# A change to a kernel

A Trainium2 kernel in raw Bass. Each change is traced through the code before it is run; then its result is given, and at the end why.

## The inputs

From the reference program:

~~~python
kernel_name = 'mk_cond_seq_d1_seqx_r4_e78fef'
_drawn_inputs = setup_inputs
def setup_inputs(seed: int=0):
    np.random.seed(seed)
    _w = jnp.asarray
    def _rec_inputs():
        import jax
        import jax.numpy as jnp
        _rk = jax.random.key(seed)
        x = -0.0002928 + 1 * jax.random.normal(jax.random.fold_in(_rk, 1), (32, 64, 256), jnp.float32)
        _lenS = 64 - jax.random.randint(jax.random.fold_in(_rk, 7), (32,), 0, max(1, 64 // 4) + 1, jnp.int32)
        _lenS2 = 64 - jax.random.randint(jax.random.fold_in(_rk, 8), (32,), 0, max(1, 64 // 4) + 1, jnp.int32)
        itok_B_0_7 = jax.random.randint(jax.random.fold_in(_rk, 11), (32,), 0, 8, jnp.int32)
        return (x, itok_B_0_7)
    x, itok_B_0_7 = _rec_inputs()
    def _L0_cond_setup():
        import jax, jax.numpy as jnp
        import numpy as np
        E, H, I = (8, 256, 1024)
        B, S = (4, 256)
        LN_EPS = 1e-12
        key = jax.random.key(seed)
        ks = jax.random.split(key, 8)
        x = jax.random.normal(ks[0], (B, S, H), dtype=jnp.float32)
        expert_idx = jax.random.randint(ks[1], (B,), 0, E, dtype=jnp.int64)
        Wi = jax.random.normal(ks[2], (E, H, I), dtype=jnp.float32) * 0.02
        bi = jnp.zeros((E, I), dtype=jnp.float32)
        Wo = jax.random.normal(ks[3], (E, I, H), dtype=jnp.float32) * 0.02
        bo = jnp.zeros((E, H), dtype=jnp.float32)
        gamma = jnp.ones((E, H), dtype=jnp.float32)
        beta = jnp.zeros((E, H), dtype=jnp.float32)
        return {'input_tensor': x, 'expert_idx': expert_idx, 'Wi': Wi, 'bi': bi, 'Wo': Wo, 'bo': bo, 'gamma': gamma, 'beta': beta}
    _L0_cond_all = _L0_cond_setup()
    _L0_cond_in = {k: v for k, v in _L0_cond_all.items() if k in ('Wi', 'bi', 'Wo', 'bo', 'gamma', 'beta')}
    del _L0_cond_all
    return {'x': x, 'itok_B_0_7': itok_B_0_7, 'L0_cond_Wi': _L0_cond_in['Wi'], 'L0_cond_bi': _L0_cond_in['bi'], 'L0_cond_Wo': _L0_cond_in['Wo'], 'L0_cond_bo': _L0_cond_in['bo'], 'L0_cond_gamma': _L0_cond_in['gamma'], 'L0_cond_beta': _L0_cond_in['beta']}
def setup_inputs(seed=0):
    import zlib
    import numpy as np
    out = dict(_drawn_inputs(seed))
    spreads = {'L0_cond_bi': (0.0, 0.1),
     'L0_cond_bo': (0.0, 0.1),
     'L0_cond_gamma': (1.0, 0.2),
     'L0_cond_beta': (0.0, 0.1)}
    factors = {}
    for name, (base, spread) in spreads.items():
        noise = np.random.default_rng([zlib.crc32(name.encode()), seed]).standard_normal(out[name].shape)
        drawn = base * np.exp(spread * noise) if base else spread * noise
        out[name] = jnp.asarray(drawn.astype(out[name].dtype))
    for name, factor in factors.items():
        out[name] = (out[name] * factor).astype(out[name].dtype)
    return out
~~~

## The kernel

This version passes the check below.

~~~python
from contextlib import ExitStack
import concourse.bass as bass
from concourse import mybir
FP32 = mybir.dt.float32
FP32R = mybir.dt.float32r
I32 = mybir.dt.int32
ALU = mybir.AluOpType
ACT = mybir.ActivationFunctionType
P = 128
LN_EPS = 1e-12
RAW_BANKS = ()
def expert_ffn(nc, xr, xt, idx, wi, wo, par, out):
    B = idx.shape[0]
    S, H = xr.shape[1:]
    E = wi.shape[0]
    IC = wo.shape[2] // H
    HC = H // P
    QUAD = 4
    N = QUAD * S
    MIN_BLOCKS = E
    MAX_BLOCKS = E + (B - 1) // QUAD
    SLOTS = QUAD * MAX_BLOCKS
    FIRST = QUAD * E
    LATER = SLOTS - FIRST
    ROWS = B + SLOTS
    BANKS = IC // 2
    SPLIT = [q for q in range(BANKS) if q not in RAW_BANKS]
    NS = len(SPLIT)
    SPLIT_CHUNKS = 2 * NS
    assert SPLIT == list(range(NS)) and NS >= 2
    WO_PIECES = [(0, IC // 2), (IC // 2, SPLIT_CHUNKS)]
    WARM_UP = (5, 4, 5)
    PIECE = 2048
    WI_RING, WO_RING, PAR_RING, XT_RING, X_RING = 3, 3, 4, 3, 6
    T_EXPERT, T_BLOCKS = SLOTS, SLOTS + MAX_BLOCKS - E
    T_ALL = T_BLOCKS + 1
    FAR = 1024.0
    ctx = ExitStack()
    with ctx:
        def sb(name, shape, dt=FP32):
            return ctx.enter_context(nc.sbuf_tensor(name, shape, dt))
        def pb(name, shape, dt=FP32):
            return ctx.enter_context(nc.psum_tensor(name, shape, dt))
        def sem(name):
            return ctx.enter_context(nc.semaphore(name))
        wi_in = sb("wi_in", [P, WI_RING, IC, HC, P])
        wi_hi = sb("wi_hi", [P, 2, IC, HC, P], FP32R)
        wi_lo = sb("wi_lo", [P, 2, IC, HC, P], FP32R)
        wo_in = sb("wo_in", [P, WO_RING, IC, H])
        wo_r = sb("wo_r", [P, 2, SPLIT_CHUNKS, 2, H], FP32R)
        params = sb("params", [P, PAR_RING, 3 * H + IC])
        xT_in = sb("xT_in", [P, XT_RING, QUAD, HC, S])
        xT_r = sb("xT_r", [P, 2, HC, 2, N], FP32R)
        xs = sb("xs", [P, X_RING, 2, H])
        h_hi = sb("h_hi", [P, 2, SPLIT_CHUNKS, N], FP32R)
        h_lo = sb("h_lo", [P, 2, SPLIT_CHUNKS, N], FP32R)
        h_raw = sb("h_raw", [P, 2, max(1, IC - SPLIT_CHUNKS), N])
        r = sb("r", [P, 2, H])
        centred = sb("centred", [P, 2, H])
        stats = sb("stats", [P, 2, 6])
        meanvar = sb("meanvar", [P, 2, 2])
        total = sb("total", [P, 2])
        less_mean = sb("less_mean", [P, 2])
        squares = sb("squares", [P, H])
        deviation = sb("deviation", [P, 2])
        var_eps = sb("var_eps", [P, 2])
        minus_half = sb("minus_half", [P, 1])
        first_bias = sb("first_bias", [P, 3, IC])
        rstd = sb("rstd", [P, 2])
        warm = sb("warm", [P, P])
        gelu_of_any = sb("gelu_of_any", [P, 1])
        idx_i = sb("idx_i", [B, B + 1], I32)
        key = sb("key", [B, B + 1])
        same = sb("same", [B, B])
        after = sb("after", [B, B])
        before = sb("before", [B, B])
        ones = sb("ones", [B, P])
        rank = sb("rank", [B, 1])
        mine = sb("mine", [B, E, QUAD])
        placed = sb("placed", [B, SLOTS])
        fours = sb("fours", [B, MAX_BLOCKS - E])
        is_lead = sb("is_lead", [B, MAX_BLOCKS - E])
        lead = sb("lead", [B, 1])
        not_later = sb("not_later", [B, 1])
        shift = sb("shift", [B, 1])
        slot_of = sb("slot_of", [B, 1])
        leads_block = sb("leads_block", [B, MAX_BLOCKS - E])
        expert_iota = sb("expert_iota", [B, E, QUAD])
        place_iota = sb("place_iota", [B, E, QUAD])
        slot_iota = sb("slot_iota", [B, LATER])
        sample_less = sb("sample_less", [B, SLOTS])
        table_base = sb("table_base", [1, T_ALL])
        table = sb("table", [1, T_ALL], I32)
        row_base = sb("row_base", [P, SLOTS // 2])
        row_of = sb("row_of", [P, SLOTS // 2], I32)
        preact = pb("preact", [P, BANKS, 512])
        sums_ps = pb("sums_ps", [P, 2, 2, 512])
        tab_ps, later_ps = sums_ps[:, 1, 0, :], sums_ps[:, 1, 1, :]
        idx_loaded = sem("idx_loaded")
        wi_loaded = [sem(f"wi_loaded{i}") for i in range(WI_RING)]
        first_wi_loaded = [[sem(f"first_wi_loaded{t}_{i}") for i in range(2)] for t in range(2)]
        first_wo_loaded = [sem(f"first_wo_loaded{i}") for i in range(2)]
        first_bias_loaded = sem("first_bias_loaded")
        wo_loaded = [sem(f"wo_loaded{i}") for i in range(WO_RING)]
        par_loaded = [sem(f"par_loaded{i}") for i in range(PAR_RING)]
        xT_loaded = [sem(f"xT_loaded{i}") for i in range(XT_RING)]
        x_loaded = [sem(f"x_loaded{i}") for i in range(X_RING)]
        stored = [sem(f"stored{i}") for i in range(X_RING)]
        const_step = sem("const_step")
        fills_done = sem("fills_done")
        sort_step = sem("sort_step")
        ranked = sem("ranked")
        permuted = sem("permuted")
        samples_ready = sem("samples_ready")
        table_ready = sem("table_ready")
        spread = sem("spread")
        rows_ready = sem("rows_ready")
        wi_hi_done = sem("wi_hi_done")
        wi_lo_done = sem("wi_lo_done")
        wo_hi_done = sem("wo_hi_done")
        wo_lo_done = [sem(f"wo_lo_done{i}") for i in range(2)]
        x_hi_done = sem("x_hi_done")
        x_ready = sem("x_ready")
        preact_ready = sem("preact_ready")
        gelu_done = sem("gelu_done")
        h_hi_done = sem("h_hi_done")
        h_lo_done = sem("h_lo_done")
        sums_part = sem("sums_part")
        xs_ready = sem("xs_ready")
        sums_taken = sem("sums_taken")
        stats_done = sem("stats_done")
        mean_done = sem("mean_done")
        deviation_done = sem("deviation_done")
        var_ready = sem("var_ready")
        rstd_ready = sem("rstd_ready")
        centred_done = sem("centred_done")
        y_ready = sem("y_ready")
        block = ctx.enter_context(nc.Block())
        def wi_half(piece):
            return piece * IC // 2, (piece + 1) * IC // 2
        def wi_piece(t, piece):
            a, b = wi_half(piece)
            return (2, b) if t == 0 and piece == 0 else (a, b)
        def wi_count(t, piece):
            return 2 * t + piece + 1
        def flat(tile, i, chunks):
            return tile[:, i, chunks[0]:chunks[1], :, :].rearrange("p c k n -> p (c k n)")
        def loads_of(t, ring):
            return 16 * (t // ring + 1)
        def entry(eng, at, hi, lo=0):
            return eng.value_load(table[0:1, at:at + 1], min_val=lo, max_val=hi)
        def samples(eng, t):
            at = QUAD * t
            return nc.values_load_multi_w_load_instructions(
                table[0:1, at:at + QUAD], engines=[eng.engine], min_val=0, max_val=ROWS - 1,
                skip_runtime_bounds_check_because="the sort places rows 0 to ROWS - 1")[1]
        def expert(eng, t):
            if t < E:
                return t
            at = T_EXPERT + t - E
            return nc.values_load(table[0:1, at:at + 1], engines=[eng.engine], min_val=0, max_val=E - 1,
                                  skip_runtime_bounds_check_because="the sort places experts 0 to E - 1")
        def row(which, t):
            return params[:, t % PAR_RING, which * H:(which + 1) * H]
        def x_got(t):
            return xT_in[:, t % XT_RING, :, :, :].rearrange("p j k s -> p k j s")
        def x_part(t, part):
            return xT_r[:, t % 2, :, part, :].rearrange("p k (j s) -> p k j s", j=QUAD)
        def slot(t, j):
            return xs[(j % 2) * S:(j % 2 + 1) * S, t % X_RING, j // 2, :]
        def load_first_wi(eng, t, i):
            half = IC // 2 * HC * P
            eng.dma_start(flat(wi_in, t, wi_half(i)), wi[t, :, i * half:(i + 1) * half],
                          max_dma_last_dim=PIECE).then_inc(first_wi_loaded[t][i], 16)
        def load_wi(eng, t, e):
            if t == WI_RING:
                eng.wait_ge(preact_ready, 1)
            if t >= WI_RING:
                eng.wait_ge(wi_lo_done, wi_count(t - WI_RING, 1))
            eng.dma_start(flat(wi_in, t % WI_RING, (0, IC)),
                          wi[bass.ds(e, 1), :, :].rearrange("o p f -> (o p) f"), max_dma_last_dim=PIECE).then_inc(wi_loaded[t % WI_RING], 16)
        def load_wo(eng, t, e):
            if t >= WO_RING:
                for piece in range(2):
                    eng.wait_ge(wo_lo_done[piece], t - WO_RING + 1)
                if RAW_BANKS:
                    eng.wait_ge(sums_part, 4 * (t - WO_RING) + 4)
            eng.dma_start(wo_in[:, t % WO_RING, :, :].rearrange("p c h -> p (c h)"),
                          wo[bass.ds(e, 1), :, :].rearrange("o p f -> (o p) f"), max_dma_last_dim=PIECE).then_inc(wo_loaded[t % WO_RING], 16)
        def load_params(eng, t, e):
            if t >= PAR_RING:
                eng.wait_ge(y_ready, 2 * (t - PAR_RING) + 2)
            eng.dma_start(params[:, t % PAR_RING, :],
                          par[bass.ds(e, 1), :, :].rearrange("o p f -> (o p) f"), max_dma_last_dim=PIECE).then_inc(par_loaded[t % PAR_RING], 16)
        def load_xT(eng, t, slots=range(QUAD)):
            if t == XT_RING:
                eng.wait_ge(preact_ready, 1)
            if t >= XT_RING:
                eng.wait_ge(x_ready, t - XT_RING + 1)
            rows = samples(eng, t)
            for j in slots:
                eng.dma_start(xT_in[:, t % XT_RING, j, :, :].rearrange("p k s -> p (k s)"),
                              xt[bass.ds(rows[j], 1), :, :].rearrange("o p f -> (o p) f")).then_inc(
                                  xT_loaded[t % XT_RING], 16)
        def rows_of(t, tile):
            return bass.IndirectOffsetOnAxis(ap=row_of[:, 2 * t + tile:2 * t + tile + 1], axis=0)
        def load_x(pool, t):
            if t >= X_RING:
                pool.wait_ge(stored[t % X_RING], 4 * loads_of(t - X_RING, X_RING))
            for tile in range(2):
                pool.indirect_dma_start(xs[:, t % X_RING, tile, :], None, xr.rearrange("o s h -> (o s) h"),
                                        rows_of(t, tile)).then_inc(x_loaded[t % X_RING], 16)
        def store(eng, t, slots):
            rows = samples(eng, t)
            for j in slots:
                eng.wait_ge(y_ready, 2 * t + j // 2 + 1)
                eng.dma_start(out[bass.ds(rows[j], 1), :, :].rearrange("o s h -> (o s) h"), slot(t, j)).then_inc(
                    stored[t % X_RING], 16)
        def from_block(eng, n, t, iteration, end, jump_first=False):
            if t == MAX_BLOCKS:
                end(t)
            elif t == MIN_BLOCKS or jump_first:
                with eng.If(n > t):
                    iteration(t, t + 1)
                    from_block(eng, n, t + 1, iteration, end, jump_first)
                    eng.nop()
                with eng.Else():
                    end(t)
                    eng.nop()
            else:
                with eng.If(n < t + 1):
                    end(t)
                    eng.nop()
                with eng.Else():
                    iteration(t, t + 1)
                    from_block(eng, n, t + 1, iteration, end, jump_first)
                    eng.nop()
        def with_next(eng, n, t, iteration, end):
            if t + 1 == MAX_BLOCKS:
                iteration(t, False)
                end(t + 1)
            elif t + 1 == MIN_BLOCKS:
                with eng.If(n > t + 1):
                    iteration(t, True)
                    with_next(eng, n, t + 1, iteration, end)
                    eng.nop()
                with eng.Else():
                    iteration(t, False)
                    end(t + 1)
                    eng.nop()
            else:
                with eng.If(n < t + 2):
                    iteration(t, False)
                    end(t + 1)
                    eng.nop()
                with eng.Else():
                    iteration(t, True)
                    with_next(eng, n, t + 1, iteration, end)
                    eng.nop()
        @block.sync
        def _(sp):
            sp.wait_ge(idx_loaded, 16)
            sp.dma_start(first_bias[:, :, :], par[0:3, :, 3 * H:3 * H + IC].rearrange("e p c -> p e c")).then_inc(first_bias_loaded, 16)
            sp.wait_ge(samples_ready, 1)
            load_xT(sp, 0, (0, 1))
            load_xT(sp, 1)
            sp.wait_ge(first_wo_loaded[0], 16)
            load_first_wi(sp, 1, 1)
            load_wi(sp, 2, 2)
            load_xT(sp, 2)
            load_wo(sp, 1, 1)
            load_wi(sp, 3, 3)
            load_xT(sp, 3)
            load_params(sp, 0, 0)
            load_wo(sp, 2, 2)
            for t in range(1, 4):
                load_params(sp, t, t)
            load_wo(sp, 3, 3)
            def iteration(t, ahead):
                if ahead:
                    e = expert(sp, t + 2)
                    load_wi(sp, t + 2, e)
                    load_xT(sp, t + 2)
                    load_wo(sp, t + 2, e)
                store(sp, t - 2, (0, 1, 2, 3) if t == 2 else (2, 3))
                if ahead:
                    load_params(sp, t + 2, e)
                store(sp, t - 1, (0, 1))
            def end(t):
                iteration(t - 2, False)
                iteration(t - 1, False)
                store(sp, t - 2, (2, 3))
                store(sp, t - 1, (0, 1, 2))
                for i in range(X_RING):
                    sp.wait_ge(stored[i], 4 * 16 * len(range(i, t, X_RING)))
            sp.wait_ge(table_ready, 1)
            n = entry(sp, T_BLOCKS, MAX_BLOCKS, MIN_BLOCKS)
            for t in range(2, MIN_BLOCKS - 2):
                iteration(t, True)
            from_block(sp, n, MIN_BLOCKS, lambda t, _: iteration(t - 2, True), end, jump_first=True)
        @block.gpsimd
        def _(pool):
            def iota(tile, pattern, base, channel_multiplier=0):
                nc.gpsimd.iota(tile, pattern, base=base, channel_multiplier=channel_multiplier,
                               allow_small_or_imprecise_dtypes=True).then_inc(const_step, 1)
            pool.wait_ge(fills_done, 1)
            nc.gpsimd.affine_select(out=before[:, :], in_=ones[:, 0:B], compare_op=ALU.is_gt, fill=0.0, base=0,
                                    pattern=[[-1, B]], channel_multiplier=1).then_inc(const_step, 1)
            iota(expert_iota[:, :, :], [[1, E], [0, QUAD]], 0)
            iota(sample_less[:, :], [[-1, SLOTS]], -B, 1)
            iota(place_iota[:, :, :], [[0, E], [1, QUAD]], 0)
            iota(table_base[:, 0:SLOTS], [[1, SLOTS]], B)
            iota(fours[:, :], [[QUAD, MAX_BLOCKS - E]], QUAD)
            iota(slot_iota[:, :], [[1, LATER]], FIRST)
            pool.wait_ge(const_step, 7)
            for half in range(2):
                iota(row_base[half * S:(half + 1) * S, :], [[2 * S, SLOTS // 2]], (B + half) * S, 1)
            def residual(t):
                pool.wait_ge(x_loaded[t % X_RING], 2 * loads_of(t, X_RING))
                pool.wait_ge(par_loaded[t % PAR_RING], loads_of(t, PAR_RING))
                for tile in range(2):
                    nc.gpsimd.tensor_tensor(xs[:, t % X_RING, tile, :], xs[:, t % X_RING, tile, :], row(0, t),
                                            ALU.add).then_inc(xs_ready, 1)
            def root(t, tile, last=False):
                at = 2 * t + tile + 1
                if not last:
                    pool.wait_ge(deviation_done, at)
                    nc.gpsimd.tensor_scalar(var_eps[:, tile:tile + 1], deviation[:, tile:tile + 1], 1.0 / H, LN_EPS,
                                            ALU.mult, ALU.add).then_inc(var_ready, 1)
                pool.wait_ge(var_ready, at)
                nc.gpsimd.tensor_tensor(rstd[:, tile:tile + 1], var_eps[:, tile:tile + 1], minus_half[:, :],
                                        ALU.pow).then_inc(rstd_ready, 1)
            def iteration(t, ahead, has=True):
                if t == 2:
                    root(0, 0)
                if t >= 2:
                    root(t - 2, 1)
                if has:
                    residual(t)
                if t >= 2:
                    root(t - 1, 0)
                if ahead:
                    load_x(pool, t + 2)
            def end(t):
                iteration(t - 2, False)
                iteration(t - 1, False)
                iteration(t, False, has=False)
                root(t - 1, 1, last=True)
            pool.wait_ge(fills_done, 3)
            pool.wait_ge(table_ready, 1)
            n = entry(pool, T_BLOCKS, MAX_BLOCKS, MIN_BLOCKS)
            pool.wait_ge(rows_ready, 2)
            load_x(pool, 0)
            pool.wait_ge(wi_loaded[2], 16)
            load_x(pool, 1)
            for t in range(MIN_BLOCKS - 2):
                iteration(t, True)
            from_block(pool, n, MIN_BLOCKS, lambda t, _: iteration(t - 2, True), end)
        @block.scalar
        def _(act):
            act.dma_start(idx_i[:, :], idx).then_inc(idx_loaded, 16)
            load_first_wi(act, 0, 0)
            load_first_wi(act, 0, 1)
            act.wait_ge(fills_done, 3)
            nc.scalar.activation(gelu_of_any[:, :], minus_half[:, :], ACT.Gelu)
            act.wait_ge(samples_ready, 1)
            load_xT(act, 0, (2, 3))
            for i, (a, z) in enumerate([(0, IC // 2), (IC // 2, IC)]):
                act.dma_start(wo_in[:, 0, a:z, :].rearrange("p c h -> p (c h)"), wo[0, :, a * H:z * H],
                              max_dma_last_dim=PIECE).then_inc(first_wo_loaded[i], 16)
            def wi_high(t, piece):
                if t < 2:
                    act.wait_ge(first_wi_loaded[t][piece], 16)
                else:
                    act.wait_ge(wi_loaded[t % WI_RING], loads_of(t, WI_RING) - (16 if t % WI_RING < 2 else 0))
                if t >= 2:
                    act.wait_ge(preact_ready, BANKS * (t - 2) + BANKS)
                nc.scalar.activation(flat(wi_hi, t % 2, wi_piece(t, piece)), flat(wi_in, t % WI_RING, wi_piece(t, piece)),
                                     ACT.Copy).then_inc(wi_hi_done, 1)
            def x_high(t):
                act.wait_ge(xT_loaded[t % XT_RING], 4 * loads_of(t, XT_RING))
                if t >= 2:
                    act.wait_ge(preact_ready, BANKS * (t - 2) + BANKS)
                nc.scalar.activation(x_part(t, 0), x_got(t), ACT.Copy).then_inc(x_hi_done, 1)
            def wo_high(t, piece):
                a, b = WO_PIECES[piece]
                if t == 0:
                    act.wait_ge(first_wo_loaded[piece], 16)
                else:
                    act.wait_ge(wo_loaded[t % WO_RING], loads_of(t, WO_RING) - (16 if t % WO_RING == 0 else 0))
                if t >= 2:
                    act.wait_ge(sums_part, 4 * (t - 2) + 4)
                nc.scalar.activation(wo_r[:, t % 2, a:b, 0, :], wo_in[:, t % WO_RING, a:b, :],
                                     ACT.Copy).then_inc(wo_hi_done, 1)
            def gelu(t, q):
                act.wait_ge(preact_ready, BANKS * t + q + 1)
                if q == 0 and t < 3:
                    act.wait_ge(first_bias_loaded, 16)
                elif q == 0:
                    act.wait_ge(par_loaded[t % PAR_RING], loads_of(t, PAR_RING))
                if q == NS and t >= 2:
                    act.wait_ge(sums_part, 4 * (t - 2) + 4)
                bias = first_bias[:, t, :] if t < 3 else params[:, t % PAR_RING, 3 * H:3 * H + IC]
                for c in (2 * q, 2 * q + 1):
                    pre = preact[:, q, (c % 2) * N:(c % 2 + 1) * N]
                    to = pre if q < NS else h_raw[:, t % 2, c - SPLIT_CHUNKS, :]
                    done = nc.scalar.activation(to, pre, ACT.Gelu, bias=bias[:, c:c + 1])
                done.then_inc(gelu_done, 1)
            def h_high(t, q):
                if q >= NS:
                    return
                act.wait_ge(gelu_done, BANKS * t + q + 1)
                if t >= 2:
                    act.wait_ge(sums_part, 4 * (t - 2) + 4)
                nc.scalar.activation(h_hi[:, t % 2, 2 * q:2 * q + 2, :].rearrange("p c n -> p (c n)"), preact[:, q, :],
                                     ACT.Copy).then_inc(h_hi_done, 1)
            def deviations(t, tile):
                at = 2 * t + tile + 1
                act.wait_ge(mean_done, at)
                act.wait_ge(deviation_done, at - 1)
                nc.scalar.activation(squares[:, :], r[:, tile, :], ACT.Square, bias=less_mean[:, tile:tile + 1],
                                     accum_out=deviation[:, tile:tile + 1]).then_inc(deviation_done, 1)
            def iteration(t, has_next):
                if t == 1:
                    wi_high(2, 0)
                    x_high(2)
                    wo_high(1, 0)
                    gelu(1, 0)
                    h_high(1, 0)
                    gelu(1, 1)
                    h_high(1, 1)
                    wo_high(1, 1)
                    gelu(1, 2)
                    h_high(1, 2)
                    wi_high(2, 1)
                    gelu(1, 3)
                    h_high(1, 3)
                    return
                if has_next:
                    wi_high(t + 1, 0)
                if t >= 3:
                    deviations(t - 2, 1)
                gelu(t, 0)
                h_high(t, 0)
                if t == 2:
                    deviations(0, 0)
                if has_next:
                    x_high(t + 1)
                if t == 2:
                    deviations(0, 1)
                wo_high(t, 0)
                gelu(t, 1)
                h_high(t, 1)
                wo_high(t, 1)
                if t >= 3:
                    deviations(t - 1, 0)
                gelu(t, 2)
                h_high(t, 2)
                if has_next:
                    wi_high(t + 1, 1)
                if t == 2:
                    deviations(1, 0)
                gelu(t, 3)
                h_high(t, 3)
            def end(t):
                deviations(t - 2, 1)
                deviations(t - 1, 0)
                store(act, t - 1, (3,))
            wi_high(0, 0)
            load_first_wi(act, 1, 0)
            x_high(0)
            wi_high(0, 1)
            act.wait_ge(table_ready, 1)
            n = entry(act, T_BLOCKS, MAX_BLOCKS, MIN_BLOCKS)
            gelu(0, 0)
            h_high(0, 0)
            wo_high(0, 0)
            gelu(0, 1)
            h_high(0, 1)
            gelu(0, 2)
            h_high(0, 2)
            wo_high(0, 1)
            gelu(0, 3)
            h_high(0, 3)
            wi_high(1, 0)
            x_high(1)
            wi_high(1, 1)
            for t in range(1, MIN_BLOCKS - 1):
                iteration(t, True)
            with_next(act, n, MIN_BLOCKS - 1, iteration, end)
        @block.vector
        def _(dve):
            steps = [0]
            def chain(ins):
                steps[0] += 1
                ins.then_inc(sort_step, 1)
                dve.wait_ge(sort_step, steps[0])
            nc.vector.memset(ones[:, :], 1.0).then_inc(fills_done, 1)
            nc.vector.memset(warm[:, :], 1.0).then_inc(fills_done, 1)
            nc.vector.memset(minus_half[:, :], -0.5).then_inc(fills_done, 1)
            nc.vector.memset(table_base[:, T_EXPERT:T_BLOCKS], 0.0).then_inc(fills_done, 1)
            nc.vector.memset(table_base[:, T_BLOCKS:T_ALL], float(E)).then_inc(fills_done, 1)
            dve.wait_ge(idx_loaded, 16)
            chain(nc.vector.tensor_copy(key[:, :], idx_i[:, :]))
            own = key[:, B:B + 1]
            dve.wait_ge(const_step, 4)
            nc.vector.scalar_tensor_tensor(same[:, :], key[:, 0:B], own, before[:, :], ALU.is_equal, ALU.mult,
                                           accum_out=rank[:, :])
            chain(nc.vector.scalar_tensor_tensor(mine[:, :, :], expert_iota[:, :, :], own,
                                                 sample_less[:, 0:FIRST].rearrange("b (e r) -> b e r", r=QUAD),
                                                 ALU.is_equal, ALU.mult))
            chain(nc.vector.scalar_tensor_tensor(placed[:, 0:FIRST].rearrange("b (e r) -> b e r", r=QUAD),
                                                 place_iota[:, :, :], rank[:, 0:1], mine[:, :, :], ALU.is_equal, ALU.mult))
            dve.wait_ge(const_step, 7)
            nc.vector.tensor_scalar(is_lead[:, :], fours[:, :], rank[:, 0:1], None, ALU.is_equal, ALU.add,
                                    accum_out=lead[:, :])
            chain(nc.vector.tensor_scalar(after[:, :], key[:, 0:B], own, None, ALU.is_gt))
            dve.wait_ge(permuted, 1)
            nc.vector.tensor_tensor(table[:, 0:FIRST], tab_ps[0:1, 0:FIRST], table_base[:, 0:FIRST], ALU.add).then_inc(
                samples_ready, 1)
            chain(nc.vector.tensor_scalar(not_later[:, :], rank[:, :], float(QUAD), -FAR, ALU.is_lt, ALU.mult))
            chain(nc.vector.scalar_tensor_tensor(shift[:, :], rank[:, :], float(FIRST - QUAD), not_later[:, :], ALU.add,
                                                 ALU.add))
            dve.wait_ge(ranked, 1)
            chain(nc.vector.scalar_tensor_tensor(slot_of[:, :], later_ps[0:B, 0:1], float(QUAD), shift[:, :], ALU.mult,
                                                 ALU.add))
            nc.vector.scalar_tensor_tensor(placed[:, FIRST:SLOTS], slot_iota[:, :], slot_of[:, 0:1],
                                           sample_less[:, FIRST:SLOTS], ALU.is_equal, ALU.mult)
            chain(nc.vector.tensor_scalar(leads_block[:, :], slot_iota[:, :].rearrange("b (t s) -> b s t", s=QUAD)[:, 0, :],
                                          slot_of[:, 0:1], None, ALU.is_equal))
            dve.wait_ge(permuted, 2)
            nc.vector.tensor_tensor(table[:, FIRST:T_ALL], later_ps[0:1, FIRST:T_ALL], table_base[:, FIRST:T_ALL],
                                    ALU.add).then_inc(table_ready, 1)
            dve.wait_ge(const_step, 9)
            dve.wait_ge(spread, 1)
            for half in range(2):
                rows = slice(half * S, (half + 1) * S)
                nc.vector.scalar_tensor_tensor(row_of[rows, :], tab_ps[rows, 256:256 + SLOTS].rearrange(
                    "p (t h) -> p h t", h=2)[:, half, :], float(S), row_base[rows, :], ALU.mult, ALU.add).then_inc(rows_ready, 1)
            dve.wait_ge(table_ready, 1)
            n = entry(dve, T_BLOCKS, MAX_BLOCKS, MIN_BLOCKS)
            def wi_low(t, piece):
                dve.wait_ge(wi_hi_done, wi_count(t, piece))
                nc.vector.tensor_tensor(flat(wi_lo, t % 2, wi_piece(t, piece)), flat(wi_in, t % WI_RING, wi_piece(t, piece)),
                                        flat(wi_hi, t % 2, wi_piece(t, piece)).bitcast(FP32), ALU.subtract).then_inc(wi_lo_done, 1)
            def wo_low(t, piece):
                a, b = WO_PIECES[piece]
                dve.wait_ge(wo_hi_done, 2 * t + piece + 1)
                nc.vector.tensor_tensor(wo_r[:, t % 2, a:b, 1, :], wo_in[:, t % WO_RING, a:b, :],
                                        wo_r[:, t % 2, a:b, 0, :].bitcast(FP32), ALU.subtract).then_inc(wo_lo_done[piece], 1)
            def x_low(t):
                dve.wait_ge(x_hi_done, t + 1)
                nc.vector.tensor_tensor(x_part(t, 1), x_got(t), x_part(t, 0).bitcast(FP32), ALU.subtract).then_inc(x_ready, 1)
            def h_low(t, q):
                if q >= NS:
                    return
                dve.wait_ge(h_hi_done, NS * t + q + 1)
                hi, lo = (x[:, t % 2, 2 * q:2 * q + 2, :].rearrange("p c n -> p (c n)") for x in (h_hi, h_lo))
                nc.vector.tensor_tensor(lo, preact[:, q, :], hi.bitcast(FP32), ALU.subtract).then_inc(h_lo_done, 1)
            def centre(t, tile):
                at = 2 * t + tile + 1
                dve.wait_ge(xs_ready, at)
                dve.wait_ge(sums_part, 4 * t + 2 * tile + 2 if t > 0 else 4)
                nc.vector.scalar_tensor_tensor(r[:, tile, :], sums_ps[:, t % 2, tile, 0:H], 1.0, xs[:, t % X_RING, tile, :],
                                               ALU.mult, ALU.add, accum_out=total[:, tile:tile + 1]).then_inc(sums_taken, 1)
                dve.wait_ge(sums_taken, at)
                nc.vector.tensor_scalar(less_mean[:, tile:tile + 1], total[:, tile:tile + 1], -1.0 / H, None,
                                        ALU.mult).then_inc(mean_done, 1)
                dve.wait_ge(mean_done, at)
                nc.vector.scalar_tensor_tensor(centred[:, tile, :], r[:, tile, :], less_mean[:, tile:tile + 1], row(1, t),
                                               ALU.add, ALU.mult).then_inc(centred_done, 1)
            def centre_last(t, tile):
                at = 2 * t + tile + 1
                dve.wait_ge(xs_ready, at)
                dve.wait_ge(sums_part, 4 * t + 2 * tile + 2 if t > 0 else 4)
                nc.vector.tensor_tensor(r[:, tile, :], sums_ps[:, t % 2, tile, 0:H], xs[:, t % X_RING, tile, :],
                                        ALU.add).then_inc(sums_taken, 1)
                dve.wait_ge(sums_taken, at)
                nc.vector.bn_stats(stats[:, tile, :], r[:, tile, :]).then_inc(stats_done, 1)
                dve.wait_ge(stats_done, 1)
                nc.vector.bn_aggr(meanvar[:, tile, :], stats[:, tile, :]).then_inc(mean_done, 1)
                dve.wait_ge(mean_done, at)
                nc.vector.tensor_scalar(var_eps[:, tile:tile + 1], meanvar[:, tile, 1:2], LN_EPS, None,
                                        ALU.add).then_inc(var_ready, 1)
                nc.vector.scalar_tensor_tensor(centred[:, tile, :], r[:, tile, :], meanvar[:, tile, 0:1], row(1, t),
                                               ALU.subtract, ALU.mult).then_inc(centred_done, 1)
            def finish(t, tile):
                at = 2 * t + tile + 1
                dve.wait_ge(centred_done, at)
                dve.wait_ge(rstd_ready, at)
                nc.vector.scalar_tensor_tensor(xs[:, t % X_RING, tile, :], centred[:, tile, :], rstd[:, tile:tile + 1],
                                               row(2, t), ALU.mult, ALU.add).then_inc(y_ready, 1)
            def iteration(t, has_next, has=True):
                if t == 1:
                    wi_low(2, 0)
                    x_low(2)
                    wo_low(1, 0)
                    h_low(1, 0)
                    h_low(1, 1)
                    wo_low(1, 1)
                    h_low(1, 2)
                    wi_low(2, 1)
                    h_low(1, 3)
                    return
                if t == 2:
                    centre(0, 0)
                    centre(0, 1)
                else:
                    centre(t - 2, 1)
                if has_next:
                    wi_low(t + 1, 0)
                if t == 2:
                    x_low(3)
                if has:
                    h_low(t, 0)
                if t == 2:
                    finish(0, 0)
                    wo_low(2, 0)
                    h_low(2, 1)
                    finish(0, 1)
                    centre(1, 0)
                else:
                    finish(t - 2, 1)
                    if has_next:
                        x_low(t + 1)
                    centre(t - 1, 0)
                    if has:
                        wo_low(t, 0)
                        h_low(t, 1)
                if has:
                    wo_low(t, 1)
                    h_low(t, 2)
                if has_next:
                    wi_low(t + 1, 1)
                if has:
                    h_low(t, 3)
                finish(t - 1, 0)
            def end(t):
                iteration(t, False, has=False)
                centre_last(t - 1, 1)
                finish(t - 1, 1)
            wi_low(0, 0)
            x_low(0)
            wi_low(0, 1)
            h_low(0, 0)
            wo_low(0, 0)
            h_low(0, 1)
            h_low(0, 2)
            wo_low(0, 1)
            h_low(0, 3)
            wi_low(1, 0)
            x_low(1)
            wi_low(1, 1)
            for t in range(1, MIN_BLOCKS - 1):
                iteration(t, True)
            with_next(dve, n, MIN_BLOCKS - 1, iteration, end)
        @block.tensor
        def _(pe):
            def warm_up(count):
                for _ in range(count):
                    nc.tensor.matmul(preact[:, 0, 0:P], warm[:, :], warm[:, :], start=True, stop=True)
            pe.wait_ge(fills_done, 2)
            warm_up(WARM_UP[0])
            one = ones[:, 0:1]
            pe.wait_ge(sort_step, 3)
            nc.tensor.matmul(tab_ps[0:1, 0:FIRST], one, placed[:, 0:FIRST], start=True, stop=True).then_inc(permuted, 1)
            pe.wait_ge(sort_step, 4)
            nc.tensor.matmul(later_ps[0:B, 0:1], after[:, :], lead[:, :], start=True, stop=True).then_inc(ranked, 1)
            warm_up(WARM_UP[1])
            pe.wait_ge(sort_step, 8)
            nc.tensor.matmul(later_ps[0:1, FIRST:SLOTS], one, placed[:, FIRST:SLOTS], start=True, stop=True)
            nc.tensor.matmul(later_ps[0:1, T_EXPERT:T_BLOCKS], key[:, B:B + 1], leads_block[:, :], start=True, stop=True)
            nc.tensor.matmul(later_ps[0:1, T_BLOCKS:T_ALL], lead[:, :], one, start=True, stop=True).then_inc(permuted, 1)
            pe.wait_ge(samples_ready, 1)
            nc.tensor.matmul(tab_ps[:, 256:256 + SLOTS], ones[:, :], placed[:, :], start=True, stop=True).then_inc(spread, 1)
            warm_up(WARM_UP[2])
            def add_both_parts(columns, weight, parts, stop):
                nc.tensor.matmul(columns, weight, parts[:, 0, :], start=False, stop=False)
                return nc.tensor.matmul(columns, weight, parts[:, 1, :], start=False, stop=stop)
            def first_product(t, q):
                raw = t == 0 and q == 0
                if raw:
                    pe.wait_ge(xT_loaded[0], 16 * QUAD)
                elif q == 0 or t == 0 and q == 1:
                    pe.wait_ge(x_ready, t + 1)
                if t >= 1:
                    if q < NS:
                        pe.wait_ge(h_lo_done, NS * (t - 1) + q + 1)
                    else:
                        pe.wait_ge(gelu_done, BANKS * (t - 1) + q + 1)
                piece, first_bank_of_piece = q // (BANKS // 2), q % (BANKS // 2) == 0
                if raw:
                    pe.wait_ge(first_wi_loaded[0][0], 16)
                elif first_bank_of_piece or t == 0 and q == 1:
                    pe.wait_ge(wi_lo_done, wi_count(t, piece))
                for c in (2 * q, 2 * q + 1):
                    columns = preact[:, q, (c % 2) * N:(c % 2 + 1) * N]
                    for k in range(HC):
                        if raw:
                            last = nc.tensor.matmul(columns.rearrange("p (j s) -> p j s", j=QUAD), wi_in[:, 0, c, k, :],
                                                    xT_in[:, 0, :, k, :], start=(k == 0), stop=(k == HC - 1))
                            continue
                        nc.tensor.matmul(columns, wi_lo[:, t % 2, c, k, :], xT_r[:, t % 2, k, 0, :], start=(k == 0),
                                         stop=False)
                        last = add_both_parts(columns, wi_hi[:, t % 2, c, k, :], xT_r[:, t % 2, k, :, :], k == HC - 1)
                last.then_inc(preact_ready, 1)
            def second_product(t, part):
                tile, half = part // 2, part % 2
                if half == 0 and t == 1:
                    pe.wait_ge(rows_ready, 2)
                elif half == 0 and t >= 2:
                    pe.wait_ge(sums_taken, 2 * (t - 2) + tile + 1)
                tokens = slice(tile * P, (tile + 1) * P)
                columns = sums_ps[:, t % 2, tile, 0:H]
                for c in range(half * IC // 2, (half + 1) * IC // 2):
                    if c % 2 == 0 and tile == 0:
                        if c < SPLIT_CHUNKS:
                            pe.wait_ge(h_lo_done, NS * t + c // 2 + 1)
                        else:
                            pe.wait_ge(gelu_done, BANKS * t + c // 2 + 1)
                    for piece, (first, _) in enumerate(WO_PIECES):
                        if c == first and tile == 0:
                            pe.wait_ge(wo_lo_done[piece], t + 1)
                    if c >= SPLIT_CHUNKS:
                        last = nc.tensor.matmul(columns, h_raw[:, t % 2, c - SPLIT_CHUNKS, tokens],
                                                wo_in[:, t % WO_RING, c, :], start=False, stop=(c == IC - 1))
                        continue
                    nc.tensor.matmul(columns, h_lo[:, t % 2, c, tokens], wo_r[:, t % 2, c, 0, :], start=(c == 0), stop=False)
                    last = add_both_parts(columns, h_hi[:, t % 2, c, tokens], wo_r[:, t % 2, c, :, :], c == IC - 1)
                last.then_inc(sums_part, 1)
            def iteration(t, _):
                for q in range(4):
                    first_product(t, q)
                    second_product(t - 1, q)
            def end(t):
                for part in range(4):
                    second_product(t - 1, part)
            for q in range(BANKS):
                first_product(0, q)
            for part in (0, 2, 1, 3):
                second_product(0, part)
            for q in range(BANKS):
                first_product(1, q)
            pe.wait_ge(table_ready, 1)
            n = entry(pe, T_BLOCKS, MAX_BLOCKS, MIN_BLOCKS)
            for t in range(2, MIN_BLOCKS):
                iteration(t, True)
            from_block(pe, n, MIN_BLOCKS, iteration, end)
def kernel(x, itok_B_0_7, L0_cond_Wi, L0_cond_bi, L0_cond_Wo, L0_cond_bo, L0_cond_gamma, L0_cond_beta):
    import numpy as np
    import concourse.bacc as bacc
    from concourse.bass_utils import run_bass_kernel_spmd
    x, Wi, bi, Wo, bo, gamma, beta = (np.asarray(a) for a in (
        x, L0_cond_Wi, L0_cond_bi, L0_cond_Wo, L0_cond_bo, L0_cond_gamma, L0_cond_beta))
    B, S, H = x.shape
    E, _, I = Wi.shape
    HC, IC = H // P, I // P
    slots = 4 * (E + (B - 1) // 4)
    experts = np.asarray(itok_B_0_7)
    rows = np.concatenate([x, np.zeros((slots, S, H), x.dtype)])
    bias = np.broadcast_to(np.concatenate([bo, gamma, beta], 1)[:, None, :], (E, P, 3 * H))
    arrays = {
        "x_rows": rows,
        "x_columns": rows.reshape(B + slots, S, HC, P).transpose(0, 3, 2, 1).reshape(B + slots, P, HC * S),
        "experts": np.concatenate([np.broadcast_to(experts, (B, B)), experts[:, None]], 1),
        "w_in": Wi.reshape(E, HC, P, IC, P).transpose(0, 2, 3, 1, 4).reshape(E, P, IC * HC * P),
        "w_out": Wo.reshape(E, IC, P, H).transpose(0, 2, 1, 3).reshape(E, P, IC * H),
        "vectors": np.concatenate([bias, bi.reshape(E, IC, P).transpose(0, 2, 1)], 2),
    }
    arrays = {name: np.ascontiguousarray(a) for name, a in arrays.items()}
    nc = bacc.Bacc("TRN2", target_bir_lowering=False, num_devices=1)
    args = [nc.dram_tensor(name, a.shape, mybir.dt.from_np(a.dtype), kind="ExternalInput").ap()
            for name, a in arrays.items()]
    y = nc.dram_tensor("y_rows", rows.shape, FP32, kind="ExternalOutput").ap()
    expert_ffn(nc, *args, y)
    result = run_bass_kernel_spmd(nc, [arrays], core_ids=[0])
    return result.results[0]["y_rows"][:B]
~~~

## The check

Each version is built for the chip and then run in the instruction-level simulator with its race detector on. The run must end, and the outputs must be finite and agree with the reference within bounds. A version can fail by a data race, a semaphore race, a deadlock, NaN or inf, wrong values, a read of memory that it has not written, or a refusal by the build. The simulator fills memory that was never written with NaN and refuses most reads of bytes that still belong to an earlier tile.

## Change 1, to the kernel above

~~~diff
--- before.py
+++ after.py
@@ -61,6 +61,7 @@
         meanvar = sb("meanvar", [P, 2, 2])
         total = sb("total", [P, 2])
         less_mean = sb("less_mean", [P, 2])
+        low_sums = sb("low_sums", [P, 2, H])
         squares = sb("squares", [P, H])
         deviation = sb("deviation", [P, 2])
         var_eps = sb("var_eps", [P, 2])
@@ -126,6 +127,8 @@
         h_hi_done = sem("h_hi_done")
         h_lo_done = sem("h_lo_done")
         sums_part = sem("sums_part")
+        low_copied = sem("low_copied")
+        residual_done = sem("residual_done")
         xs_ready = sem("xs_ready")
         sums_taken = sem("sums_taken")
         stats_done = sem("stats_done")
@@ -320,7 +323,12 @@
                 pool.wait_ge(par_loaded[t % PAR_RING], loads_of(t, PAR_RING))
                 for tile in range(2):
                     nc.gpsimd.tensor_tensor(xs[:, t % X_RING, tile, :], xs[:, t % X_RING, tile, :], row(0, t),
-                                            ALU.add).then_inc(xs_ready, 1)
+                                            ALU.add).then_inc(residual_done, 1)
+            def add_low(t, tile):
+                pool.wait_ge(residual_done, 2 * t + tile + 1)
+                pool.wait_ge(low_copied, 2 * t + tile + 1)
+                nc.gpsimd.tensor_tensor(xs[:, t % X_RING, tile, :], low_sums[:, tile, :],
+                                        xs[:, t % X_RING, tile, :], ALU.add).then_inc(xs_ready, 1)
             def root(t, tile, last=False):
                 at = 2 * t + tile + 1
                 if not last:
@@ -331,6 +339,11 @@
                 nc.gpsimd.tensor_tensor(rstd[:, tile:tile + 1], var_eps[:, tile:tile + 1], minus_half[:, :],
                                         ALU.pow).then_inc(rstd_ready, 1)
             def iteration(t, ahead, has=True):
+                if t == 1:
+                    add_low(0, 0)
+                    add_low(0, 1)
+                if t >= 3:
+                    add_low(t - 2, 1)
                 if t == 2:
                     root(0, 0)
                 if t >= 2:
@@ -338,6 +351,7 @@
                 if has:
                     residual(t)
                 if t >= 2:
+                    add_low(t - 1, 0)
                     root(t - 1, 0)
                 if ahead:
                     load_x(pool, t + 2)
@@ -414,6 +428,12 @@
                     act.wait_ge(sums_part, 4 * (t - 2) + 4)
                 nc.scalar.activation(h_hi[:, t % 2, 2 * q:2 * q + 2, :].rearrange("p c n -> p (c n)"), preact[:, q, :],
                                      ACT.Copy).then_inc(h_hi_done, 1)
+            def copy_low(t, tile):
+                at = 2 * t + tile + 1
+                act.wait_ge(sums_part, 4 * t + 2 * tile + 2 if t > 0 else 4)
+                if t >= 1:
+                    act.wait_ge(xs_ready, at - 2)
+                nc.scalar.activation(low_sums[:, tile, :], sums_ps[:, t % 2, tile, H:2 * H], ACT.Copy).then_inc(low_copied, 1)
             def deviations(t, tile):
                 at = 2 * t + tile + 1
                 act.wait_ge(mean_done, at)
@@ -425,6 +445,8 @@
                     wi_high(2, 0)
                     x_high(2)
                     wo_high(1, 0)
+                    copy_low(0, 0)
+                    copy_low(0, 1)
                     gelu(1, 0)
                     h_high(1, 0)
                     gelu(1, 1)
@@ -439,23 +461,28 @@
                 if has_next:
                     wi_high(t + 1, 0)
                 if t >= 3:
-                    deviations(t - 2, 1)
+                    copy_low(t - 2, 1)
                 gelu(t, 0)
                 h_high(t, 0)
+                if t >= 3:
+                    deviations(t - 2, 1)
                 if t == 2:
                     deviations(0, 0)
                 if has_next:
                     x_high(t + 1)
                 if t == 2:
                     deviations(0, 1)
+                    copy_low(1, 0)
                 wo_high(t, 0)
                 gelu(t, 1)
                 h_high(t, 1)
+                if t >= 3:
+                    copy_low(t - 1, 0)
                 wo_high(t, 1)
+                gelu(t, 2)
+                h_high(t, 2)
                 if t >= 3:
                     deviations(t - 1, 0)
-                gelu(t, 2)
-                h_high(t, 2)
                 if has_next:
                     wi_high(t + 1, 1)
                 if t == 2:
@@ -463,7 +490,9 @@
                 gelu(t, 3)
                 h_high(t, 3)
             def end(t):
+                copy_low(t - 2, 1)
                 deviations(t - 2, 1)
+                copy_low(t - 1, 0)
                 deviations(t - 1, 0)
                 store(act, t - 1, (3,))
             wi_high(0, 0)
@@ -571,7 +600,7 @@
                                                ALU.add, ALU.mult).then_inc(centred_done, 1)
             def centre_last(t, tile):
                 at = 2 * t + tile + 1
-                dve.wait_ge(xs_ready, at)
+                dve.wait_ge(residual_done, at)
                 dve.wait_ge(sums_part, 4 * t + 2 * tile + 2 if t > 0 else 4)
                 nc.vector.tensor_tensor(r[:, tile, :], sums_ps[:, t % 2, tile, 0:H], xs[:, t % X_RING, tile, :],
                                         ALU.add).then_inc(sums_taken, 1)
@@ -605,12 +634,12 @@
                 if t == 2:
                     centre(0, 0)
                     centre(0, 1)
-                else:
-                    centre(t - 2, 1)
                 if has_next:
                     wi_low(t + 1, 0)
                 if t == 2:
                     x_low(3)
+                else:
+                    centre(t - 2, 1)
                 if has:
                     h_low(t, 0)
                 if t == 2:
@@ -620,9 +649,9 @@
                     finish(0, 1)
                     centre(1, 0)
                 else:
-                    finish(t - 2, 1)
                     if has_next:
                         x_low(t + 1)
+                    finish(t - 2, 1)
                     centre(t - 1, 0)
                     if has:
                         wo_low(t, 0)
@@ -704,7 +733,7 @@
                                          stop=False)
                         last = add_both_parts(columns, wi_hi[:, t % 2, c, k, :], xT_r[:, t % 2, k, :, :], k == HC - 1)
                 last.then_inc(preact_ready, 1)
-            def second_product(t, part):
+            def second_product(t, part, is_last=False):
                 tile, half = part // 2, part % 2
                 if half == 0 and t == 1:
                     pe.wait_ge(rows_ready, 2)
@@ -725,8 +754,17 @@
                         last = nc.tensor.matmul(columns, h_raw[:, t % 2, c - SPLIT_CHUNKS, tokens],
                                                 wo_in[:, t % WO_RING, c, :], start=False, stop=(c == IC - 1))
                         continue
-                    nc.tensor.matmul(columns, h_lo[:, t % 2, c, tokens], wo_r[:, t % 2, c, 0, :], start=(c == 0), stop=False)
-                    last = add_both_parts(columns, h_hi[:, t % 2, c, tokens], wo_r[:, t % 2, c, :, :], c == IC - 1)
+                    if is_last and tile == 1:
+                        nc.tensor.matmul(columns, h_lo[:, t % 2, c, tokens], wo_r[:, t % 2, c, 0, :], start=(c == 0), stop=False)
+                        last = add_both_parts(columns, h_hi[:, t % 2, c, tokens], wo_r[:, t % 2, c, :, :], c == IC - 1)
+                        continue
+                    both = wo_r[:, t % 2, c, :, :].rearrange("p w h -> p (w h)")
+                    if c > 0:
+                        nc.tensor.matmul(columns, h_lo[:, t % 2, c, tokens], wo_r[:, t % 2, c, 0, :], start=False, stop=False)
+                    last = nc.tensor.matmul(sums_ps[:, t % 2, tile, 0:2 * H], h_hi[:, t % 2, c, tokens], both, start=(c == 0),
+                                            stop=(c == IC - 1))
+                    if c == 0:
+                        nc.tensor.matmul(columns, h_lo[:, t % 2, c, tokens], wo_r[:, t % 2, c, 0, :], start=False, stop=False)
                 last.then_inc(sums_part, 1)
             def iteration(t, _):
                 for q in range(4):
@@ -734,7 +772,7 @@
                     second_product(t - 1, q)
             def end(t):
                 for part in range(4):
-                    second_product(t - 1, part)
+                    second_product(t - 1, part, is_last=True)
             for q in range(BANKS):
                 first_product(0, q)
             for part in (0, 2, 1, 3):
~~~

### Trace

1. The hunks in order.
 - New SBUF `low_sums` [P, 2, H].
 - New semaphores `low_copied` and `residual_done`.
 - Pool: `residual` increments `residual_done`; new `add_low` adds `low_sums` into `xs` and increments `xs_ready`.
 - Pool `iteration`: `add_low(0,0)` and `(0,1)` at t=1, `(t-2,1)` from t=3, `(t-1,0)` from t=2.
 - ACT: new `copy_low` moves `sums_ps[..., H:2H]` to `low_sums`; it is placed in `iteration` and `end`, and some `deviations` calls move.
 - DVE: `centre_last` waits on `residual_done`; `centre(t-2,1)` moves after `wi_low`; `finish(t-2,1)` moves after `x_low`.
 - PE: `second_product` uses one 512-column matmul per chunk, except for tile 1 of the last block (`is_last=True` from `end`).

2. Sizes. H=256, IC=8, E=8, MAX_BLOCKS=15, SLOTS=60. `low_sums` adds 2048 bytes per partition. The large tiles come to about 194 KB and the sort tiles to about 3 KB, so the total is near 199,500 bytes against about 212,992 usable. Space closes with over 10 KiB left.

3. PE arithmetic. `both = wo_r[:, t % 2, c, :, :].rearrange("p w h -> p (w h)")` is contiguous, since wo_r is [P, 2, chunks, 2, H]: 512 columns, high then low. The output `sums_ps[:, t % 2, tile, 0:2 * H]` is 512 fp32, exactly 2 KiB. The Trainium skill's PSUM page limits a matmul to one bank, and this fills one. Columns 0:H get h_hi·wo_hi and H:2H get h_hi·wo_lo; h_lo·wo_hi goes to 0:H. The same three products remain.

4. Does the order at c=0 lose a term? The wide matmul carries `start=(c == 0)` and comes first; h_lo follows with start=False. The skill says the first matmul clears the bank's bits and overwrites its outputs, and later ones add. For c>0, h_lo precedes the wide one, both accumulating. The increment sits on c=3 or c=7, where the wide matmul is last. For t=0 the part order 0, 2, 1, 3 interleaves tiles, but each tile has its own bank. This closes.

5. Do the wider writes hit the sort's PSUM? `tab_ps[:, 256:316]` shares bank (1,0). `second_product(1, 0)` and `(1, 2)` both run `pe.wait_ge(rows_ready, 2)`, and the DVE reads of `tab_ps` and `later_ps` precede those increments. Block 0 uses `sums_ps[:, 0]`. Closed.

6. Values on DVE. `xs` becomes x + bo + low, and `centre` adds `sums_ps[..., 0:H]`, so r is complete. For the last tile 1, `if is_last and tile == 1` accumulates all parts in 0:H, no `copy_low` or `add_low` runs for it, and `centre_last` reads xs after `residual_done` ≥ 2(n-1)+2, which the final residual supplies. Both sides agree.

7. Counts. `low_copied` sequence: (0,0)=1, (0,1)=2 in ACT t=1; (1,0)=3 in t=2; (1,1)=4 and (2,0)=5 in t=3. At the end with n blocks: (n-2,1)=2n-2, (n-1,0)=2n-1. Pool's sequence: t=1 gives 1, 2; t=2 gives 3; t=3 gives 4, 5; `iteration(n, False, has=False)` gives 2n-2, 2n-1. Each matches `2 * t + tile + 1`. No call is skipped or doubled; `xs_ready` counts likewise.

8. Hazards around `copy_low`. RAW on PSUM: it waits for `sums_part` 4t+2·tile+2, or 4 for block 0. WAR against PE: ACT → `low_copied` → `add_low` → `xs_ready` → `centre` → `sums_taken` → PE's wait `2 * (t - 2) + tile + 1`. Can ACT and DVE read one bank together? `centre` of that tile waits for `xs_ready`, which follows the copy. PE is then writing the other tile's bank or the other t % 2 pair. Closed.

9. Reuse of `low_sums[:, tile]`. `act.wait_ge(xs_ready, at - 2)` for t≥1 requires `add_low(t-1, tile)` complete. Block 0 writes two untouched slots. The Pool RAW on `xs` is covered by `pool.wait_ge(residual_done, ...)`. `add_low` has only SBUF operands, so GPSIMD's ban on PSUM is respected; this is why ACT does the copy.

10. Does ACT hang at t=1? `copy_low(0,0)` waits for `sums_part` 4, before `gelu(1,0)`. PE issues `second_product(0)` before `first_product(1)`; it needs h_lo and wo_lo of block 0, which are in both preambles. Closed.

11. t=2. ACT: `deviations(0,0)`, `x_high(3)`, `deviations(0,1)`, `copy_low(1,0)` (`sums_part` 6, `xs_ready` 1), then `wo_high(2,0)`. PE reaches 6 after `first_product(2,1)` and part 1 of block 1; these need h_lo of block 1, wo_lo of block 1 and loads for block 2, all from trip 1. DVE's `centre(0,*)` needs Pool trip 1, fed by ACT trip 1. DVE `wo_low(2,0)` follows `finish(0,0)`, whose root needs the first deviation, already issued. `centre(1,0)` needs `add_low(1,0)`, reached after roots (0,0), (0,1) and `residual(2)`. No cycle.

12. t=5 as a middle trip. ACT: `copy_low(3,1)` needs `sums_part` 16, finished in PE trip 4, and `xs_ready` 6, Pool trip 4. DVE: `centre(3,1)` needs that copy through Pool, then `h_low(5,0)` and `x_low(6)`. ACT's `x_high(6)` follows `deviations(3,1)`, whose mean comes from the earlier `centre(3,1)`. `finish(3,1)` follows. `copy_low(4,0)` needs `sums_part` 18, after `first_product(5,1)`, and `xs_ready` 7. `centre(4,0)` then proceeds; `deviations(4,0)` sits after `h_high(5,2)`, which depends on `first_product(5,2)`, needing block 4's h_lo and block 5's wi_lo. Pool's `residual(5)` before `add_low(4,0)` needs params of block 5, issued after `finish(1,1)`. No cycle.

13. Moved DVE calls: does `centre(t-2,1)` still follow the last readers of r, less_mean and deviation tile 1? `finish(t-3,1)` of the previous trip waited for that rstd, which follows ACT's deviation and Pool's root. `centre(t-1,0)` still follows `finish(t-2,1)`. Closed.

14. End for n=8. PE's parts of block 7 wait for `sums_taken` 11 and 12, from centres of block 5 in trips 6 and 7. ACT copies (6,1), then its deviation, then (7,0). DVE's trip 8 runs centre(6,1), finish(6,1), centre(7,0), finish(7,0), then `centre_last(7,1)`. Pool matches and ends with `root(7, 1, last=True)`. Orders agree.

15. Weighing: no fault was found. The riskiest access is ACT's new read of `sums_ps[..., H:2H]` against DVE and the next PE write; `dve.wait_ge(xs_ready, at)` before `sums_taken` closes it. The remaining doubt is an unlisted builder limit on the 512-column fp32r matmul. A pass is forecast.

Verdict before the run: it passes the check (chance of passing: 90 in 100).

### Result

The version passed the check. It also gave the right result on a Trainium2 chip.

## Why change 1 passed

A near version read memory that it had not written, or went out of bounds:

~~~text
RuntimeError: Attempt to read data for sbuf tensor r (id: 18) accessed memory that's uninitialized
~~~

From that version to this one (the hunks that bear on the fault; 3 others are left out):

~~~diff
--- before.py
+++ after.py
@@ -62,4 +62,5 @@
         total = sb("total", [P, 2])
         less_mean = sb("less_mean", [P, 2])
+        low_sums = sb("low_sums", [P, 2, H])
         squares = sb("squares", [P, H])
         deviation = sb("deviation", [P, 2])
@@ -127,4 +128,5 @@
         h_lo_done = sem("h_lo_done")
         sums_part = sem("sums_part")
+        low_copied = sem("low_copied")
         residual_done = sem("residual_done")
         xs_ready = sem("xs_ready")
@@ -325,6 +327,6 @@
             def add_low(t, tile):
                 pool.wait_ge(residual_done, 2 * t + tile + 1)
-                pool.wait_ge(sums_part, 4 * t + 2 * tile + 2 if t > 0 else 4)
-                nc.gpsimd.tensor_tensor(xs[:, t % X_RING, tile, :], r[:, tile, :],
+                pool.wait_ge(low_copied, 2 * t + tile + 1)
+                nc.gpsimd.tensor_tensor(xs[:, t % X_RING, tile, :], low_sums[:, tile, :],
                                         xs[:, t % X_RING, tile, :], ALU.add).then_inc(xs_ready, 1)
             def root(t, tile, last=False):
@@ -427,4 +429,10 @@
                 nc.scalar.activation(h_hi[:, t % 2, 2 * q:2 * q + 2, :].rearrange("p c n -> p (c n)"), preact[:, q, :],
                                      ACT.Copy).then_inc(h_hi_done, 1)
+            def copy_low(t, tile):
+                at = 2 * t + tile + 1
+                act.wait_ge(sums_part, 4 * t + 2 * tile + 2 if t > 0 else 4)
+                if t >= 1:
+                    act.wait_ge(xs_ready, at - 2)
+                nc.scalar.activation(low_sums[:, tile, :], sums_ps[:, t % 2, tile, H:2 * H], ACT.Copy).then_inc(low_copied, 1)
             def deviations(t, tile):
                 at = 2 * t + tile + 1
@@ -438,4 +446,6 @@
                     x_high(2)
                     wo_high(1, 0)
+                    copy_low(0, 0)
+                    copy_low(0, 1)
                     gelu(1, 0)
                     h_high(1, 0)
~~~

The wide matmul leaves the h_hi·wo_lo sums in `sums_ps[:, t % 2, tile, H:2 * H]`, and by the Trainium skill's PSUM page GpSimd cannot read PSUM. `copy_low` therefore has ScalarE move them into `low_sums`, and `add_low` reads that tile after `pool.wait_ge(low_copied, 2 * t + tile + 1)`. This handoff is where the change could most easily break.

In the near version Pool read `r[:, tile, :]` behind a `sums_part` wait. That semaphore reports PE's sums in PSUM and says nothing about `r`. The only writers of `r` are `centre` and `centre_last`. `centre(0, 0)` first waits for `xs_ready`, which `add_low(0, 0)` itself increments, so no write of `r` could come first. The message, uninitialized `r`, fits; it names the tensor but not the instruction, so `add_low(0, 0)` is the likely reader.

Here `copy_low(0, 0)` writes the half first and `low_copied` reports it. Reuse is ordered by `act.wait_ge(xs_ready, at - 2)`, and PE's overwrite of the bank by `sums_taken`, which follows `xs_ready`. The deciding rule, that a read needs an earlier write, is the check's and shows in the message. The chip run gave the right result too.

The trace in hindsight. The forecast was right. Steps 7, 8 and 9 decided it: the `low_copied` counts, the copy ahead of both `centre` and PE's next write, and the `xs_ready` guard on reuse. Steps 10 to 12 and 14 carry the freedom from deadlock. Recounted for t=5: `copy_low(3, 1)` waits for `sums_part` 16 and `xs_ready` 6, `copy_low(4, 0)` for 18 and 7, as written. One phrase of step 11 is wrong, without effect on its conclusion: the loads for block 2 are issued in SP's preamble, and only the splits made from them, such as `wi_low(2, 0)` and `x_low(2)`, come from trip 1. The result settles step 15's doubt about a builder limit on the 512-column matmul: the build took it.

To carry over. When a partial sum in PSUM is handed to GpSimd through an SBUF tile, check which instruction writes that tile before the first read and that the wait counts that write, not only the matmul behind it.
